# A change to a kernel

A Trainium2 kernel in Tile for eight cores. Each change is traced through the code before it is run; then its result is given, and at the end why.

## The inputs

From the reference program:

~~~python
kernel_name = 'mk_seq_preln_d1_jaxref_r8_6ce528'
_drawn_inputs = setup_float32
def setup_float32(seed: int=0):
    np.random.seed(seed)
    _w = jnp.asarray
    def _L0_attn_setup():
        import jax, jax.numpy as jnp
        import numpy as np
        key = jax.random.key(0)
        ks = jax.random.split(key, 5)
        B, S, D = (1, 512, 256)
        H, Dh = (16, 128)
        scale = 1.0 / np.sqrt(D).astype(np.float32)
        return {'x': jax.random.normal(ks[0], (B, S, D), dtype=jnp.float32), 'W_K': jax.random.normal(ks[1], (H, Dh, D), dtype=jnp.float32) * scale, 'W_Q': jax.random.normal(ks[2], (H, Dh, D), dtype=jnp.float32) * scale, 'W_V': jax.random.normal(ks[3], (H, Dh, D), dtype=jnp.float32) * scale, 'W_O': jax.random.normal(ks[4], (D, H * Dh), dtype=jnp.float32) * scale}
    _L0_attn_in = _L0_attn_setup()
    def _L0_ffn_setup():
        import jax, jax.numpy as jnp
        import numpy as np
        EPS = 1e-08
        def _quantize(w):
            gamma = jnp.mean(jnp.abs(w))
            return jnp.clip(jnp.round(w / (gamma + EPS)), -1.0, 1.0)
        def _bitlinear(x, w):
            return jnp.matmul(x, _quantize(w).T)
        key = jax.random.key(0)
        k1, k2, k3, k4 = jax.random.split(key, 4)
        d, h = (256, 704)
        x = jax.random.normal(k1, (4, 256, d), dtype=jnp.float32)
        w1 = jax.random.normal(k2, (h, d), dtype=jnp.float32)
        w2 = jax.random.normal(k3, (h, d), dtype=jnp.float32)
        w3 = jax.random.normal(k4, (d, h), dtype=jnp.float32)
        return {'x': x, 'w1': w1, 'w2': w2, 'w3': w3}
    _L0_ffn_in = _L0_ffn_setup()
    _d = {'L0_attn_x': _L0_attn_in['x'], 'L0_attn_W_K': _L0_attn_in['W_K'], 'L0_attn_W_Q': _L0_attn_in['W_Q'], 'L0_attn_W_V': _L0_attn_in['W_V'], 'L0_attn_W_O': _L0_attn_in['W_O'], 'L0_ffn_w1': _L0_ffn_in['w1'], 'L0_ffn_w2': _L0_ffn_in['w2'], 'L0_ffn_w3': _L0_ffn_in['w3']}
    _x0 = _d['L0_attn_x']
    _d['L0_attn_x'] = jax.random.normal(jax.random.fold_in(jax.random.key(0), 1), (4, 1024, 256), dtype=_x0.dtype)
    del _x0
    return _d
def setup_float32(seed=0):
    import zlib
    import numpy as np
    out = dict(_drawn_inputs(seed))
    spreads = {}
    factors = {}
    for name, (base, spread) in spreads.items():
        noise = np.random.default_rng([zlib.crc32(name.encode()), seed]).standard_normal(out[name].shape)
        drawn = base * np.exp(spread * noise) if base else spread * noise
        out[name] = jnp.asarray(drawn.astype(out[name].dtype))
    for name, factor in factors.items():
        out[name] = (out[name] * factor).astype(out[name].dtype)
    return out
def setup_inputs():
    return {k: jnp.asarray(v).astype(jnp.bfloat16) for k, v in setup_float32(0).items()}
~~~

## The kernel

This version passes the check below.

~~~python
from concourse import mybir
import concourse.bass as bass
from concourse.libnrt import (
    PhysicalAddress,
    get_dma_mask_from_physical,
    logical_to_physical_core_id,
)
BF = mybir.dt.bfloat16
F32 = mybir.dt.float32
ACTF = mybir.ActivationFunctionType
OP = mybir.AluOpType
AX = mybir.AxisListType
POOL = mybir.EngineType.Pool
GROUP = [list(range(8))]
def input_shard_spec():
    return {
        "L0_attn_x": (("core_a", "core_b"), None, None),
        "L0_attn_W_K": ("hbm", None, None),
        "L0_attn_W_Q": ("hbm", None, None),
        "L0_attn_W_V": ("hbm", None, None),
        "L0_attn_W_O": (None, "hbm"),
    }
def route(arm, rank):
    logical = arm.logical - arm.logical % 8 + rank
    phys = logical_to_physical_core_id(logical, arm.node_id_4, trn_type="TRN2")
    pa = PhysicalAddress.from_phys(phys, node_id=arm.node_id_4)
    return pa.pnc, pa.rid, get_dma_mask_from_physical(arm.pa.phys, phys)
def bits(mask, n=16):
    out = 0
    for e in range(16):
        if mask >> e & 1 and n:
            out |= 1 << e
            n -= 1
    return out
def popcount(mask):
    return bin(mask).count("1")
class Plan:
    HOP = 0.18
    def __init__(self, psum):
        self.tasks, self.done, self.now = [], {}, 0.0
        self.free = dict(act=0.0, dve=0.0, pool=0.0)
        self.held = {k: [0.0] * n for k, n in psum.items()}
    def add(self, name, fn, pe=0.0, after=(), chain=(), psum=None, bufs=1):
        self.tasks.append((name, fn, pe, after, chain, psum, bufs))
    def ready(self, task):
        name, fn, pe, after, chain, psum, bufs = task
        if any(a not in self.done for a in after):
            return None
        at = max([self.done[a] for a in after], default=0.0)
        if psum:
            at = max(at, *self.held[psum][:bufs])
        return at
    def emit(self, task):
        name, fn, pe, after, chain, psum, bufs = task
        at = max(self.now, self.ready(task)) if pe else self.ready(task)
        if pe:
            self.now = at + pe
            at = self.now
        picks, first = [], None
        for step in chain:
            ends = {e: max(at + self.HOP, self.free.get(e, 0.0)) + us for e, us in step.items()}
            e = min(ends, key=ends.get)
            self.free[e] = at = ends[e]
            first = at if first is None else first
            if len(step) > 1:
                picks.append(e)
        if psum:
            self.held[psum] = self.held[psum][bufs:] + [first + self.HOP] * bufs
        self.done[name] = at + self.HOP
        fn(*picks)
    def run(self):
        while self.tasks:
            best = None
            for task in sorted(self.tasks, key=lambda t: t[2] > 0):
                at = self.ready(task)
                if at is None:
                    continue
                if at <= self.now:
                    best = (at, task)
                    break
                if best is None or at < best[0] - 1e-9:
                    best = (at, task)
            assert best, [t[0] for t in self.tasks]
            self.tasks.remove(best[1])
            self.emit(best[1])
def kernel(tc, ins, outs):
    nc = tc.nc
    x, wk, wq, wv, wo = (ins["L0_attn_" + k] for k in ("x", "W_K", "W_Q", "W_V", "W_O"))
    w1, w2, w3 = (ins["L0_ffn_" + k] for k in ("w1", "w2", "w3"))
    out = outs[0]
    H = 8
    HID = 704
    KO = [0, 128, 256, 384, 512, 576]
    PE = mybir.EngineType.PE
    DVE = mybir.EngineType.DVE
    ACT = mybir.EngineType.Activation
    SC = 1.0 / float(128.0) ** 0.5
    with (
        tc.sbuf_pool(name="const", bufs=1) as cp,
        tc.sbuf_pool(name="work", bufs=2) as wp,
        tc.sbuf_pool(name="probs", bufs=30) as pp,
        tc.psum_pool(name="ps_s", bufs=4) as ps_s,
        tc.psum_pool(name="ps_z", bufs=2) as ps_z,
        tc.psum_pool(name="ps_m", bufs=2) as ps_m,
    ):
        xs = cp.tile([128, 8, 256], BF, name="xs")
        xv = x[0].rearrange("(t p) d -> p t d", p=128)
        for i in range(4):
            eng = nc.sync if i % 2 == 0 else nc.scalar
            eng.dma_start(out=xs[:, 2 * i : 2 * i + 2, :], in_=xv[:, 2 * i : 2 * i + 2, :])
        wqT = cp.tile([128, 2, H * 128], BF, name="wqT")
        wkT = cp.tile([128, 2, H * 128], BF, name="wkT")
        wvT = cp.tile([128, 2, H * 128], BF, name="wvT")
        woT = cp.tile([128, H, 256], BF, name="woT")
        w1T = cp.tile([128, 2, HID], BF, name="w1T")
        w2T = cp.tile([128, 2, HID], BF, name="w2T")
        w3T = cp.tile([128, 6, 256], BF, name="w3T")
        for src, dst in ((wq, wqT), (wk, wkT), (wv, wvT)):
            nc.sync.dma_start(out=dst[:], in_=src.rearrange("h p d -> (h p) d"), transpose=True)
        nc.sync.dma_start(out=w1T[:], in_=w1[:, :], transpose=True)
        nc.sync.dma_start(out=w2T[:], in_=w2[:, :], transpose=True)
        nc.sync.dma_start(out=w3T[:, 0:5, :], in_=w3[:, 0:640], transpose=True)
        nc.sync.dma_start(out=w3T[:, 5, :], in_=w3[:, 576:704], transpose=True)
        nc.sync.dma_start(out=woT[:], in_=wo[:, :], transpose=True)
        par_s = nc.sync.partition_id() % 2
        par_pe = []
        xo = cp.tile([128, 4, 256], BF, name="xo")
        xmv = x[0].rearrange("(c h p) d -> h p c d", h=2, p=128)
        nc.sync.dma_start(
            out=xo[:], in_=xmv[bass.ds(1 - par_s, 1), :, :, :].rearrange("o p c d -> (o p) c d")
        )
        ident = cp.tile([128, 128], BF, name="ident")
        nc.gpsimd.memset(ident[:], 1.0)
        nc.gpsimd.affine_select(
            out=ident[:], in_=ident[:], pattern=[[-1, 128]], compare_op=OP.is_equal,
            fill=0.0, base=0, channel_multiplier=1,
        )
        tri = cp.tile([128, 2, 128], BF, name="tri")
        nc.gpsimd.memset(tri[:], 1.0)
        nc.gpsimd.affine_select(
            out=tri[:], in_=tri[:], pattern=[[0, 2], [1, 128]], compare_op=OP.is_ge, fill=0.0, base=0,
            channel_multiplier=-1,
        )
        ones_f = cp.tile([128, 128], F32, name="ones_f")
        nc.vector.memset(ones_f[:], 1.0)
        epsc = cp.tile([128, 1], F32, name="epsc")
        nc.vector.memset(epsc[:], 1e-5)
        mhalf = cp.tile([128, 2], F32, name="mhalf")
        nc.vector.memset(mhalf[:], -0.5)
        warm = cp.tile([128, 512], BF, name="warm")
        nc.vector.memset(warm[:], 0.5)
        qk = cp.tile([128, H, 2, 1024], BF, name="qk")
        V = cp.tile([128, 8, H, 130], BF, name="V")
        nc.gpsimd.memset(V[:, :, :, 128:130], 1.0)
        xT = cp.tile([128, 2, 1024], BF, name="xT")
        xh = cp.tile([128, 8, 256], BF, name="xh")
        gat = cp.tile([128, 4, 8, 256], BF, name="gat")
        recv = cp.tile([128, 4, 256], F32, name="recv")
        send = cp.tile([128, 4, 256], F32, name="send")
        def heat(n):
            p = ps_z.tile([128, 512], F32, name="heat", tag="z")
            for _ in range(n):
                nc.tensor.matmul(p[:], warm[:, 0:128], warm[:], start=True, stop=True)
        late = []
        def stats_of(a):
            st = wp.tile([128, 6], F32, name="st", tag="st", bufs=8)
            nc.vector.bn_stats(st[:], a)
            return st[:]
        def stats(src, dst):
            sts = [wp.tile([128, 6], F32, name="st", tag="st", bufs=8) for _ in src]
            for st, a in zip(sts, src):
                nc.vector.bn_stats(st[:], a)
            for st, b in zip(sts, dst):
                nc.vector.bn_aggr(b, st[:])
        def normalize(dst, src, mv, rs):
            nc.vector.tensor_scalar(
                out=dst, in0=src, scalar1=mv[:, 0:1], scalar2=rs, op0=OP.subtract, op1=OP.mult
            )
        mv1 = cp.tile([128, 8, 2], F32, name="mv1")
        ve1 = cp.tile([128, 8], F32, name="ve1")
        rs1 = cp.tile([128, 8], F32, name="rs1")
        nb1 = cp.tile([128, 8], F32, name="nb1")
        def ln_stats(i):
            ts = range(2 * i, 2 * i + 2)
            stats([xs[:, t, :] for t in ts], [mv1[:, t, :] for t in ts])
        def ln_pow(i):
            sl = slice(2 * i, 2 * i + 2)
            nc.vector.tensor_scalar(out=ve1[:, sl], in0=mv1[:, sl, 1], scalar1=1e-5, scalar2=None, op0=OP.add)
            nc.gpsimd.tensor_tensor(out=rs1[:, sl], in0=ve1[:, sl], in1=mhalf[:], op=OP.pow)
        def ln_sqrt(i):
            sl = slice(2 * i, 2 * i + 2)
            nc.scalar.activation(ve1[:, sl], mv1[:, sl, 1], ACTF.Sqrt, bias=epsc[:])
        def ln_rec(i):
            sl = slice(2 * i, 2 * i + 2)
            nc.vector.reciprocal(rs1[:, sl], ve1[:, sl])
        def ln_apply(i):
            t = 2 * i + 1
            if i >= 2:
                for t in (2 * i, 2 * i + 1):
                    normalize(xh[:, t, :], xs[:, t, :], mv1[:, t, :], rs1[:, t : t + 1])
                return
            nc.vector.scalar_tensor_tensor(
                out=nb1[:, t : t + 1], in0=mv1[:, t, 0:1], scalar=-1.0, in1=rs1[:, t : t + 1], op0=OP.mult,
                op1=OP.mult,
            )
            nc.scalar.activation(
                xh[:, t, :], xs[:, t, :], ACTF.Identity, scale=rs1[:, t : t + 1], bias=nb1[:, t : t + 1]
            )
            t = 2 * i
            normalize(xh[:, t, :], xs[:, t, :], mv1[:, t, :], rs1[:, t : t + 1])
        def ln_transpose(i, eng="dve"):
            pt = ps_m.tile([128, 2, 2, 128], BF, name="pt", tag="m")
            for t in range(2):
                for c in range(2):
                    nc.tensor.transpose(pt[:, c, t, :], xh[:, 2 * i + t, c * 128 : c * 128 + 128], ident[:])
            evac(eng, xT[:, :, 256 * i : 256 * i + 256].rearrange("p c (t q) -> p c t q", t=2), pt[:])
        def evac(eng, o, i):
            if eng == "act":
                nc.scalar.copy(o, i)
            else:
                nc.vector.tensor_copy(o, i)
        early = {}
        def proj_half(p, h, i):
            ts = slice(256 * i, 256 * i + 256)
            for c in range(2):
                nc.tensor.matmul(
                    p[:, ts], wqT[:, c, h * 128 : h * 128 + 128], xT[:, c, ts], start=c == 0, stop=c == 1
                )
        def proj_early(h):
            early[h, 0, 0] = ps_s.tile([128, 512], F32, name="p", tag="s")
            proj_half(early[h, 0, 0], h, 0)
        def proj_qk(h, w, half, eng):
            ts, hs = slice(512 * half, 512 * half + 512), slice(h * 128, h * 128 + 128)
            if (h, w, half) in early:
                p = early[h, w, half]
                proj_half(p, h, 1)
            else:
                p = ps_s.tile([128, 512], F32, name="p", tag="s")
                for c in range(2):
                    nc.tensor.matmul(p[:], (wqT, wkT)[w][:, c, hs], xT[:, c, ts], start=c == 0, stop=c == 1)
            evac(eng, qk[:, h, w, ts], p[:])
            if (h, w, half) == PAR_AT:
                par_pe.append(nc.tensor.partition_id() % 2)
        PAR_AT = (3, 0, 0)
        def proj_v(t, g, eng):
            p = ps_s.tile([128, 512], F32, name="p", tag="s")
            for c in range(2):
                nc.tensor.matmul(
                    p[:], xT[:, c, t * 128 : t * 128 + 128], wvT[:, c, g * 512 : g * 512 + 512],
                    start=c == 0, stop=c == 1,
                )
            evac(eng, V[:, t, g * 4 : g * 4 + 4, 0:128], p[:].rearrange("p (h e) -> p h e", h=4))
        rz = cp.tile([128, 4, H, 2, 1], F32, name="rz")
        zTs = [cp.tile([128, H, 256], BF, name=f"zT{c}") for c in range(4)]
        where = {}
        znorm = {}
        def scores(c, h, g, eng=None):
            q0, j0 = c * 256, 2 * g
            w = 384 if g == c else 512
            s = ps_s.tile([128, 512], F32, name="s", tag="s")
            e = pp.tile([128, 512], BF, name="e", tag="e")
            for i in range(2):
                skip = 128 if g == c and i else 0
                nc.tensor.matmul(
                    s[:, 256 * i : 256 * i + 256 - skip],
                    qk[:, h, 1, (j0 + i) * 128 : (j0 + i) * 128 + 128],
                    qk[:, h, 0, q0 + skip : q0 + 256], start=True, stop=True,
                )
                where[c, h, j0 + i] = (e, 256 * i, q0 + skip)
            nc.scalar.activation(e[:, 0:w], s[:, 0:w], ACTF.Exp, scale=SC)
            if g == c:
                d = e[:].rearrange("p (i q) -> p i q", i=2)[:, :, 0:128]
                if eng == "pool":
                    nc.gpsimd.affine_select(
                        out=d, in_=d, pattern=[[0, 2], [1, 128]], compare_op=OP.is_ge, fill=0.0, base=0,
                        channel_multiplier=-1,
                    )
                else:
                    nc.vector.tensor_tensor(out=d, in0=d, in1=tri[:], op=OP.mult)
        def values(c, h):
            q0 = c * 256
            if h % 2 == 0:
                znorm[c, h // 2] = wp.tile([128, 2, 2, 128], BF, name="zn", tag="zn", bufs=3)
            zn = znorm[c, h // 2]
            z = ps_z.tile([128, 2, 130], F32, name="z", tag="z")
            for t in range(2):
                n = 2 * c + t + 1
                for j in range(n):
                    e, off, qs = where[c, h, j]
                    o = off + q0 + t * 128 - qs
                    nc.tensor.matmul(
                        z[:, t, 0:129], e[:, o : o + 128], V[:, j, h, 0:129], start=j == 0, stop=j == n - 1
                    )
            nc.vector.reciprocal(rz[:, c, h, :, :], z[:, :, 128:129])
            nc.vector.tensor_tensor(
                out=zn[:, h % 2, :, :], in0=z[:, :, 0:128], in1=rz[:, c, h, :, :].to_broadcast([128, 2, 128]),
                op=OP.mult,
            )
        def flip(c, hp, eng, heads=(0, 1)):
            zn = znorm[c, hp]
            n = len(heads)
            pool, tag = (ps_s, "s") if n == 1 else (ps_m, "m")
            pt = pool.tile([128, n, 2, 128], BF, name="pt", tag=tag)
            for i, hh in enumerate(heads):
                for t in range(2):
                    nc.tensor.transpose(pt[:, i, t, :], zn[:, hh, t, :], ident[:])
            h = 2 * hp + heads[0]
            evac(eng, zTs[c][:, h : h + n, :], pt[:].rearrange("p a t q -> p a (t q)"))
        rows = {}
        def out_rows(c, w, heads=range(H)):
            off = (par_pe[0] if w else 1 - par_pe[0]) * 128
            if heads[0] == 0:
                rows[c, w] = ps_m.tile([128, 256], F32, name="po", tag="m")
            for h in heads:
                nc.tensor.matmul(
                    rows[c, w][:], zTs[c][:, h, bass.ds(off, 128)], woT[:, h, :], start=h == 0, stop=h == H - 1
                )
        def out_theirs(c, first=0):
            out_rows(c, 0, range(first, H))
            nc.vector.tensor_tensor(out=send[:, c, :], in0=rows[c, 0][:], in1=xo[:, c, :], op=OP.add)
        mine = {}
        def out_mine(c, first=0):
            out_rows(c, 1, range(first, H))
            if c < 3:
                mine[c] = cp.tile([128, 256], F32, name=f"mine{c}")
                nc.vector.tensor_copy(mine[c][:], rows[c, 1][:])
            else:
                mine[c] = rows[c, 1]
        sums = cp.tile([128, 4], F32, name="sums")
        nc.vector.memset(sums[:], 0.0)
        wviews = [w[:].rearrange("p c n -> p (c n)") for w in (w1T, w2T, w3T)]
        th = cp.tile([128, 2, 3], F32, name="th")
        junk = cp.tile([128, 6 * 256], BF, name="junk")
        def quant_scale(i, eng):
            v = (wviews[0], wviews[1], wviews[2][:, 0:1280], wviews[2][64:128, 1280:1536])[i]
            p, n = v.shape
            acc = sums[128 - p : 128, i : i + 1]
            if eng == "act":
                nc.scalar.activation(junk[128 - p : 128, 0:n], v, ACTF.Abs, accum_out=acc)
            else:
                nc.vector.reduce_sum(out=acc, in_=v, axis=AX.X, apply_absolute_value=True)
        def quant_join():
            nc.vector.tensor_tensor(out=sums[:, 2:3], in0=sums[:, 2:3], in1=sums[:, 3:4], op=OP.add)
        def quant_total():
            tot = ps_m.tile([128, 3], F32, name="tot", tag="m")
            nc.tensor.matmul(tot[:], ones_f[:], sums[:, 0:3], start=True, stop=True)
            for i, sgn in enumerate((0.5, -0.5)):
                nc.vector.tensor_scalar(
                    out=th[:, i, :], in0=tot[:], scalar1=sgn / (HID * 256.0), scalar2=sgn * 1e-8,
                    op0=OP.mult, op1=OP.add,
                )
        low = [cp.tile([128, 6 * 256], BF, name=f"low{i}") for i in range(3)]
        def quant_low(i):
            v = wviews[i]
            nc.vector.tensor_scalar(
                out=low[i][:, 0 : v.shape[1]], in0=v, scalar1=th[:, 1, i : i + 1], scalar2=None, op0=OP.is_lt
            )
        def quant_high(i):
            v = wviews[i]
            nc.vector.tensor_scalar(out=v, in0=v, scalar1=th[:, 0, i : i + 1], scalar2=None, op0=OP.is_gt)
        def quant_sub(i, k, eng):
            v = wviews[i]
            n = v.shape[1] // 2
            sl = slice(k * n, k * n + n)
            (nc.gpsimd if eng == "pool" else nc.vector).tensor_tensor(
                out=v[:, sl], in0=v[:, sl], in1=low[i][:, sl], op=OP.subtract
            )
        ff = {}
        def ffn_stats(c):
            x1 = wp.tile([128, 256], F32, name="x1", tag="x1")
            nc.vector.tensor_tensor(out=x1[:], in0=mine[c][:], in1=recv[:, c, :], op=OP.add)
            mv = wp.tile([128, 2], F32, name="mv", tag="mv")
            rs = wp.tile([128, 1], F32, name="rs", tag="rs")
            stats([x1[:]], [mv[:]])
            ve = wp.tile([128, 1], F32, name="ve", tag="ve")
            nc.vector.tensor_scalar(out=ve[:], in0=mv[:, 1:2], scalar1=1e-5, scalar2=None, op0=OP.add)
            nc.gpsimd.tensor_tensor(out=rs[:], in0=ve[:], in1=mhalf[:, 0:1], op=OP.pow)
            ff[c] = [x1, mv, rs]
        def ffn_norm(c):
            x1, mv, rs = ff[c]
            xn = wp.tile([128, 256], BF, name="xn", tag="xn")
            normalize(xn[:], x1[:], mv, rs[:])
            ff[c] = [x1, xn]
        def ffn_flip(c):
            xn = ff[c][1]
            pt = ps_m.tile([128, 2, 128], BF, name="pt2", tag="m")
            for d in range(2):
                nc.tensor.transpose(pt[:, d, :], xn[:, d * 128 : d * 128 + 128], ident[:])
            xnT = wp.tile([128, 2, 128], BF, name="xnT", tag="xnT")
            nc.vector.tensor_copy(xnT[:], pt[:])
            ff[c].append(xnT)
        def ffn_up(c, half):
            ffn_mm(c, half)
            ffn_gate(c, half)
        def ffn_mm(c, half):
            xnT = ff[c][2]
            if half == 0:
                ff[c].append(wp.tile([128, 6, 128], BF, name="hid", tag="hid"))
                ff[c].append(wp.tile([128, 6, 128], BF, name="sg", tag="sg"))
            sg = ff[c][4]
            n = 2 if half else 4
            hp = [ps_s.tile([128, 4, 128], F32, name=f"hp{i}", tag="s") for i in range(2)]
            for dst, wT in zip(hp, (w1T, w2T)):
                for k in range(n):
                    o = KO[4 * half + k]
                    for d in range(2):
                        nc.tensor.matmul(
                            dst[:, k, :], wT[:, d, o : o + 128], xnT[:, d, :], start=d == 0, stop=d == 1
                        )
            hs = slice(4 * half, 4 * half + n)
            nc.scalar.activation(sg[:, hs, :], hp[0][:, 0:n, :], ACTF.Tanh, scale=0.5)
            ups[c, half] = hp[1]
        ups = {}
        def ffn_gate(c, half):
            hid, sg = ff[c][3:5]
            n = 2 if half else 4
            hs = slice(4 * half, 4 * half + n)
            nc.vector.scalar_tensor_tensor(
                out=hid[:, hs, :], in0=sg[:, hs, :], scalar=1.0, in1=ups[c, half][:, 0:n, :], op0=OP.add, op1=OP.mult
            )
        def ffn_down(c):
            ffn_sum(c)
            ffn_out(c)
        def ffn_sum(c):
            x1, hid = ff[c][0], ff[c][3]
            y = ps_m.tile([128, 256], F32, name="y", tag="m")
            for k in range(6):
                nc.tensor.matmul(y[:], hid[:, k, :], w3T[:, k, :], start=k == 0, stop=k == 5)
            ff[c].append(y)
        def ffn_out(c):
            x1, y = ff[c][0], ff[c][-1]
            nc.vector.scalar_tensor_tensor(
                out=gat[:, c, 0, :], in0=y[:], scalar=0.5, in1=x1[:], op0=OP.mult, op1=OP.add
            )
        fine = cp.tile([128, 4 * H * 2], F32, name="fine")
        okc = cp.tile([128, 1], F32, name="okc")
        okall = cp.tile([128, 8, 1], F32, name="okall")
        badi = cp.tile([1, 1], mybir.dt.int32, name="badi")
        def count_fine():
            v = rz[:].rearrange("p c h t o -> p (c h t o)")
            nc.vector.tensor_scalar(out=fine[:], in0=v, scalar1=1e-12, scalar2=None, op0=OP.is_ge)
            nc.vector.scalar_tensor_tensor(
                out=fine[:], in0=v, scalar=1e12, in1=fine[:], op0=OP.is_le, op1=OP.mult
            )
            nc.vector.reduce_sum(out=okc[:], in_=fine[:], axis=AX.X)
        def count_bad():
            tot = ps_m.tile([128, 8], F32, name="okt", tag="m")
            nc.tensor.matmul(tot[:], ones_f[:], okall[:].rearrange("p r o -> p (r o)"), start=True, stop=True)
            got = cp.tile([1, 1], F32, name="got")
            nc.vector.reduce_sum(out=got[:], in_=tot[0:1, :], axis=AX.X)
            nc.vector.tensor_scalar(
                out=badi[:], in0=got[:], scalar1=-1.0, scalar2=8.0 * 128 * 64, op0=OP.mult, op1=OP.add
            )
        def exact(h, t):
            n = 128 * (t + 1)
            sc = wp.tile([128, 1024], F32, name="sc", tag="sc", bufs=1)
            for k in range(0, n, 512):
                m = min(n, k + 512)
                s = ps_s.tile([128, 512], F32, name="s", tag="s")
                nc.tensor.matmul(
                    s[:, 0 : m - k], qk[:, h, 0, t * 128 : t * 128 + 128], qk[:, h, 1, k:m], start=True, stop=True
                )
                nc.vector.tensor_copy(sc[:, k:m], s[:, 0 : m - k])
            nc.gpsimd.affine_select(
                out=sc[:, n - 128 : n], in_=sc[:, n - 128 : n], pattern=[[-1, 128]],
                compare_op=OP.is_ge, fill=-1e10, base=0, channel_multiplier=1,
            )
            top = wp.tile([128, 1], F32, name="top", tag="top")
            nc.vector.reduce_max(out=top[:], in_=sc[:, 0:n], axis=AX.X)
            nc.vector.tensor_scalar(out=top[:], in0=top[:], scalar1=-SC, scalar2=None, op0=OP.mult)
            e = wp.tile([128, 1024], BF, name="ex", tag="ex", bufs=1)
            nc.scalar.activation(e[:, 0:n], sc[:, 0:n], ACTF.Exp, scale=SC, bias=top[:])
            eT = wp.tile([128, 1024], BF, name="eT", tag="eT", bufs=1)
            z = ps_z.tile([128, 2, 130], F32, name="z", tag="z")
            for j in range(t + 1):
                pt = ps_m.tile([128, 128], BF, name="pe", tag="m")
                nc.tensor.transpose(pt[:], e[:, j * 128 : j * 128 + 128], ident[:])
                nc.vector.tensor_copy(eT[:, j * 128 : j * 128 + 128], pt[:])
            for j in range(t + 1):
                nc.tensor.matmul(
                    z[:, 0, 0:129], eT[:, j * 128 : j * 128 + 128], V[:, j, h, 0:129], start=j == 0, stop=j == t
                )
            nc.vector.reciprocal(top[:], z[:, 0, 128:129])
            zn = wp.tile([128, 128], BF, name="zx", tag="zx")
            nc.vector.tensor_scalar(out=zn[:], in0=z[:, 0, 0:128], scalar1=top[:], scalar2=None, op0=OP.mult)
            pt = ps_m.tile([128, 128], BF, name="pe", tag="m")
            nc.tensor.transpose(pt[:], zn[:], ident[:])
            nc.vector.tensor_copy(zTs[t // 2][:, h, t % 2 * 128 : t % 2 * 128 + 128], pt[:])
        ov = out.rearrange("b (c h p) d -> b c p h d", h=2, p=128)
        line = []
        def send_exchange(c, arm):
            pid, rid, mask = route(arm, (arm.logical % 8) ^ 1)
            line[0].remote_dma(
                recv[:, c, :], send[:, c, :], remote_sem=line[1][c],
                pid=pid, routing_id=rid, dma_engine_mask=bits(mask),
            )
            line[0].wait_inc(line[1][c], popcount(bits(mask)), acquire=[recv[:, c, :]])
        def send_gather(c, arm):
            me = arm.logical % 8
            sets = line[2][c]
            if me:
                pid, rid, mask = route(arm, 0)
                line[0].remote_dma(
                    gat[:, c, me, :], gat[:, c, 0, :], remote_sem=sets[me * len(sets) // 8],
                    pid=pid, routing_id=rid, dma_engine_mask=bits(mask),
                )
            else:
                need = [0] * len(sets)
                for r in range(1, 8):
                    logical = arm.logical - arm.logical % 8
                    src = logical_to_physical_core_id(logical + r, arm.node_id_4, trn_type="TRN2")
                    need[r * len(sets) // 8] += popcount(bits(get_dma_mask_from_physical(src, arm.pa.phys)))
                w = 8 // len(sets)
                for k, n in enumerate(need):
                    line[0].wait_inc(sets[k], n, acquire=[gat[:, c, w * k : w * k + w, :]])
        def talk(xc, gc):
            for arm in tc.SwitchCoreId([POOL]):
                if xc is not None:
                    send_exchange(xc, arm)
                if gc is not None:
                    send_gather(gc, arm)
            if gc is not None:
                for b in range(4):
                    (nc.scalar if b % 2 and gc == 3 else nc.sync).dma_start(
                        out=ov[b, gc], in_=gat[:, gc, 2 * b : 2 * b + 2, :]
                    )
        with tc.manual_schedule(engines={PE, DVE, ACT, POOL}):
            heat(9)
            ln_stats(0)
            ln_sqrt(0)
            for t in (2, 3):
                bn = stats_of(xs[:, t, :])
                late.append((mv1[:, t, :], bn))
            ln_rec(0)
            ln_apply(0)
            for dst, bn in late:
                nc.vector.bn_aggr(dst, bn)
            ln_sqrt(1)
            ln_rec(1)
            ln_apply(1)
            nc.scalar.activation(epsc[:], mhalf[:, 0:1], ACTF.Exp)
            ln_transpose(0)
            heat(3)
            ln_transpose(1)
            for h in range(3):
                proj_early(h)
            ln_stats(2)
            ln_pow(2)
            ln_stats(3)
            ln_pow(3)
            ln_apply(2)
            ln_apply(3)
            nc.gpsimd.memset(gat[:, :, 1:8, :].bitcast(F32), 0.0)
        plan = Plan(dict(s=4, z=2, m=2))
        F = lambda f, *a: (lambda *picks: f(*a, *picks))
        OUT = dict(dve=0.593, act=0.478)
        def p_qk(h, half):
            for w in range(2):
                plan.add(
                    f"qk{w}{h}{half}", F(proj_qk, h, w, half), 0.263 if (h, w, half) in early else 0.526, [f"x{half}", f"w{w}"], [OUT], "s"
                )
        def p_v(t, g):
            plan.add(f"v{t}{g}", F(proj_v, t, g), 0.526, [f"x{t // 4}", "w2"], [OUT], "s")
        def p_attn(c, h):
            for g in range(c, -1, -1):
                n = 384 if g == c else 512
                chain = [dict(act=0.051 + 0.833e-3 * n)]
                if g == c:
                    chain.append(dict(pool=0.4, dve=0.25))
                plan.add(
                    f"s{c}{h}{g}", F(scores, c, h, g), n / 1950,
                    [f"qk0{h}{c // 2}", f"qk1{h}{c // 2}"] + [f"qk1{h}0"], chain, "s",
                )
            plan.add(
                f"z{c}{h}", F(values, c, h), 0.066 * (4 * c + 3),
                (["u20"] if (c, h) == (3, 7) else []) + [f"s{c}{h}{g}" for g in range(c + 1)] + [f"v{t}{h // 4}" for t in range(2 * c + 2)],
                [dict(dve=0.2), dict(dve=0.335)], "z",
            )
            if (c, h // 2) == (3, 3):
                plan.add(
                    f"f33{'ab'[h % 2]}", lambda eng: flip(c, 3, eng, (h % 2,)), 0.132,
                    [f"z{c}{h}", "o0" if h % 2 else "z37"], [dict(dve=0.2, act=0.27)], "s",
                )
            elif h % 2:
                plan.add(
                    f"f{c}{h // 2}", F(flip, c, h // 2), 0.264, [f"z{c}{h - 1}", f"z{c}{h}"],
                    [dict(dve=0.331, act=0.478)], "m",
                )
        def p_out(c, gc=None):
            flips = [f"f{c}{k}" for k in range(4)]
            plan.add(f"t{c}", F(out_theirs, c), 1.05, flips + ["wo"], [dict(dve=0.335)], "m")
            plan.add(f"e{c}", F(talk, c, gc), 0, [f"t{c}"] + ([f"d{gc}"] if gc is not None else []), [dict(pool=1.0)])
            plan.add(f"m{c}", F(out_mine, c), 1.05, flips + ["wo"], [dict(dve=0.335)], "m")
        def p_norm(c):
            plan.add(
                f"r{c}", F(ffn_stats, c), 0, [f"e{c}", f"m{c}"],
                [dict(dve=0.335), dict(dve=0.335), dict(dve=0.08), dict(dve=0.08), dict(pool=0.6)],
            )
            plan.add(f"n{c}", F(ffn_norm, c), 0, [f"r{c}"], [dict(dve=0.33)])
            plan.add(f"b{c}", F(ffn_flip, c), 0.132, [f"n{c}"], [dict(dve=0.25)], "m")
        def p_ffn(c):
            for half in range(2):
                plan.add(
                    f"u{c}{half}", F(ffn_up, c, half), 0.54 if half else 1.06, [f"b{c}", "q0", "q1"],
                    [dict(act=0.27 if half else 0.48), dict(dve=0.33 if half else 0.6)], "s", 2,
                )
            plan.add(
                f"d{c}", F(ffn_down, c), 0.79, [f"u{c}0", f"u{c}1", "q2"],
                [dict(dve=0.335)], "m",
            )
        def p_scale():
            for i in range(4):
                us = dict(act=1.35, dve=1.55) if i < 3 else dict(act=0.36, dve=0.335)
                plan.add(f"a{i}", F(quant_scale, i), 0, ["ffw", f"z1{3 + i}"], [us])
            plan.add("az", lambda: nc.vector.memset(w3T[0:64, 5, :], 0.0), 0, ["a3"], [dict(dve=0.1)])
            plan.add("aj", quant_join, 0, [f"a{i}" for i in range(4)], [dict(dve=0.07)])
            plan.add("th", F(quant_total), 0.1, ["aj"], [dict(dve=0.4)], "m")
        def p_quant(i):
            plan.add(f"l{i}", F(quant_low, i), 0, ["th", f"z2{2 * i}"], [dict(dve=0.56)])
            plan.add(f"h{i}", F(quant_high, i), 0, [f"l{i}", f"z2{2 * i + 1}"], [dict(dve=0.56)])
            for k in range(2):
                plan.add(f"s{i}{k}", F(quant_sub, i, k), 0, [f"h{i}"], [dict(pool=1.6, dve=0.5)])
            plan.add(f"q{i}", lambda: None, 0, [f"s{i}{k}" for k in range(2)])
        with tc.manual_schedule(engines={PE, DVE, ACT}):
            with tc.collective(
                replica_groups=GROUP, shared_outs=[recv[:], gat[:], okall[:]], sems=10
            ) as cc:
                line[:] = cc, cc.sems[0:4], [[g] for g in cc.sems[4:7]] + [cc.sems[7:9]]
                plan.done.update(x0=0.0, x2=3.3, w0=0.0, w1=1.4, w2=3.4, ffw=14.0, wo=20.0)
                p_qk(0, 0)
                p_qk(1, 0)
                plan.free.update(dve=3.3, act=0.0, pool=6.0)
                for t in range(4):
                    p_v(t, 0)
                p_qk(2, 0)
                p_qk(3, 0)
                for i in (2, 3):
                    plan.add(f"lt{i}", F(ln_transpose, i), 0.264, ["x2"], [dict(dve=0.331, act=0.478)], "m")
                plan.add("x1", lambda: None, 0, ["lt2", "lt3"])
                for h in range(4):
                    p_attn(0, h)
                    p_attn(1, h)
                for t in range(4):
                    p_v(t, 1)
                for h in range(4, 8):
                    p_qk(h, 0)
                for h in range(4, 8):
                    p_attn(0, h)
                    p_attn(1, h)
                for t in range(4, 8):
                    p_v(t, 0)
                for h in range(4):
                    p_qk(h, 1)
                p_scale()
                p_attn(2, 0)
                p_attn(2, 1)
                p_out(0)
                p_quant(0)
                p_attn(2, 2)
                p_attn(2, 3)
                p_out(1)
                p_quant(1)
                for t in range(4, 8):
                    p_v(t, 1)
                for h in range(4, 8):
                    p_qk(h, 1)
                p_norm(0)
                p_quant(2)
                p_attn(2, 4)
                p_attn(2, 5)
                p_norm(1)
                p_ffn(0)
                p_attn(2, 6)
                p_attn(2, 7)
                p_ffn(1)
                p_attn(3, 0)
                p_attn(3, 1)
                p_out(2, 0)
                for h in range(2, 5):
                    p_attn(3, h)
                plan.add("g1", F(talk, None, 1), 0, ["e2"], [dict(pool=3.0)])
                p_norm(2)
                for h in range(5, 8):
                    p_attn(3, h)
                plan.add(
                    "o0", F(out_rows, 3, 0, range(6)), 0.79, ["f30", "f31", "f32", "b2", "d1", "z37", "f33a"], [dict(none=0)], "m"
                )
                plan.add(
                    "u20", F(ffn_up, 2, 0), 1.06, ["b2", "z35"], [dict(act=0.48), dict(dve=0.6)], "s", 2
                )
                plan.run()
                out_theirs(3, 6)
                talk(3, None)
                out_mine(3)
                ffn_mm(2, 1)
                heat(4)
                ffn_stats(3)
                ffn_gate(2, 1)
                ffn_norm(3)
                ffn_sum(2)
                ffn_flip(3)
                ffn_out(2)
                talk(None, 2)
                count_fine()
                ffn_up(3, 0)
                ffn_up(3, 1)
                ffn_down(3)
                cc.remote_dma_broadcast_einops(
                    okall[:], okc[:], remote_sem=cc.sems[9], repeat="R p f -> S p R f"
                )
                cc.wait_inc(cc.sems[9], 16, acquire=[okall[:]])
                count_bad()
                talk(None, 3)
        bad = nc.values_load(badi[0:1, 0:1], min_val=0, max_val=8 * 128 * 64)
        with tc.If(bad > 0):
            for t in range(8):
                for h in range(H):
                    exact(h, t)
            with tc.collective(replica_groups=GROUP, shared_outs=[recv[:], gat[:]], sems=9) as cc:
                line[:] = cc, cc.sems[0:4], [[g] for g in cc.sems[4:7]] + [cc.sems[7:9]]
                for c in range(4):
                    out_theirs(c)
                    talk(c, None)
                    out_mine(c)
                    ffn_stats(c)
                    ffn_norm(c)
                    ffn_flip(c)
                    ffn_up(c, 0)
                    ffn_up(c, 1)
                    ffn_down(c)
                    talk(None, c)
~~~

## The check

Each version is built for the chip and then run in the instruction-level simulator with its race detector on. The run must end, and the outputs must be finite and agree with the reference within bounds. A version can fail by a data race, a semaphore race, a deadlock, NaN or inf, wrong values, a read of memory that it has not written, or a refusal by the build. The simulator fills memory that was never written with NaN and refuses most reads of bytes that still belong to an earlier tile. Tile gives a tile its slot at its first write; tiles of one tag take their slots in the order in which the code first writes them, while other ready work may be reordered; a deadlock over slots is found when the kernel is built. The race detector takes semaphore waits and drains, with what follows from them, as order. Queue order serves between TensorE's matmuls and transposes, except in the row-tile case below; on another engine it does not order a compute instruction's write after an earlier compute instruction's read, whatever the distance. It also counts as data races, when nothing orders them, two engines on one PSUM bank and 32-partition quadrant, reads included; two matmuls from different row tiles of one tiling mode into one bank and quadrant; and two Pool instructions in which different Q7 cores both read or both write the same 16 partitions, the cores being counted from each operand's start partition. A wait on an engine's compute instruction covers its earlier compute instructions. Most reads of SBUF or PSUM bytes last written under another tensor's name are refused, padding included.

## Change 1, to the kernel above

~~~diff
--- before.py
+++ after.py
@@ -604,10 +604,8 @@
                     f"u{c}{half}", F(ffn_up, c, half), 0.54 if half else 1.06, [f"b{c}", "q0", "q1"],
                     [dict(act=0.27 if half else 0.48), dict(dve=0.33 if half else 0.6)], "s", 2,
                 )
-            plan.add(
-                f"d{c}", F(ffn_down, c), 0.79, [f"u{c}0", f"u{c}1", "q2"],
-                [dict(dve=0.335)], "m",
-            )
+            if c == 0:
+                plan.add("d0", F(ffn_down, 0), 0.79, ["u00", "u01", "q2"], [dict(dve=0.335)], "m")
         def p_scale():
             for i in range(4):
                 us = dict(act=1.35, dve=1.55) if i < 3 else dict(act=0.36, dve=0.335)
@@ -678,12 +676,11 @@
                 p_out(2, 0)
                 for h in range(2, 5):
                     p_attn(3, h)
-                plan.add("g1", F(talk, None, 1), 0, ["e2"], [dict(pool=3.0)])
                 p_norm(2)
                 for h in range(5, 8):
                     p_attn(3, h)
                 plan.add(
-                    "o0", F(out_rows, 3, 0, range(6)), 0.79, ["f30", "f31", "f32", "b2", "d1", "z37", "f33a"], [dict(none=0)], "m"
+                    "o0", F(out_rows, 3, 0, range(6)), 0.79, ["f30", "f31", "f32", "b2", "z37", "f33a"], [dict(none=0)], "m"
                 )
                 plan.add(
                     "u20", F(ffn_up, 2, 0), 1.06, ["b2", "z35"], [dict(act=0.48), dict(dve=0.6)], "s", 2
@@ -692,10 +689,13 @@
                 out_theirs(3, 6)
                 talk(3, None)
                 out_mine(3)
+                ffn_sum(1)
                 ffn_mm(2, 1)
-                heat(4)
+                heat(1)
                 ffn_stats(3)
                 ffn_gate(2, 1)
+                ffn_out(1)
+                talk(None, 1)
                 ffn_norm(3)
                 ffn_sum(2)
                 ffn_flip(3)
~~~

### Trace

1. The diff, hunk by hunk.
- `p_ffn`: the planned task `d{c}` is kept only for c = 0. Task `d1` (`ffn_down(1)`: a `ps_m` tile of tag "m", a write to `gat[:, 1, 0, :]`) leaves the plan.
- Task `g1` (`talk(None, 1)`: gather semaphore set `line[2][1]` and output rows of chunk 1) leaves the plan.
- `o0` loses its predecessor `d1`; it allocates `rows[3, 0]` in tag "m".
- Tail: `ffn_sum(1)` is put after `out_mine(3)`, `heat(4)` becomes `heat(1)` (tag "z"), and `ffn_out(1)` and `talk(None, 1)` go after `ffn_gate(2, 1)`. Touched: tag "m" (2 banks), `ff[1]` tiles `x1` and `hid` of pool "work" (`bufs=2`), and `gat[:, 1]`.

2. Can the planner still finish? `Plan.run` asserts if a task waits on a name that never finishes. The names removed are `d1` and `g1`. `d1` was named only in `o0`, which drops it, and `g1` by nobody. In `p_out(2, 0)`, gc = 0 asks for `d0`, which is still added by `p_ffn(0)`. `p_ffn` is called for 0 and 1 only, so the planner completes. Tasks `u10` and `u11` remain, so `ff[1]` holds x1, xn, xnT, hid and sg when the tail begins.

3. Operands of the moved `ffn_sum(1)`. It reads `hid` of chunk 1, written by `ffn_gate(1, 0)` and `ffn_gate(1, 1)` during the plan, and `w3T`. The old `d1` named "q2" for `w3T`; `plan.run()` empties the task list, so the quantising of `w3T` has been issued before the tail. Its data dependency is tracked anyway. `ff[1].append(y)` puts y last, and `ffn_out(1)` takes `ff[1][-1]`, so the index is right.

4. PSUM tag "m", two slots. Order of first writes in the tail, up to `pt2` of chunk 3: `rows[3, 0]` (in `o0`), `rows[3, 1]`, y of chunk 1, y of chunk 2, `pt2` of chunk 3. Does y1 get a bank? It takes the one of `rows[3, 0]`, whose last reader is the add into `send[:, 3, :]` in `out_theirs(3, 6)`, earlier on VectorE. y2 takes the bank of `rows[3, 1]`, read as `mine[3]` by the add in `ffn_stats(3)`; that add does not wait for y2. `pt2` takes y1's bank, freed by `ffn_out(1)`, which stands before `ffn_flip(3)`. By this tag alone there is no cycle, provided `ffn_stats(3)` can run.

5. `hid` and `sg`, two slots each. Chunk 2's `hid` is first written at `u20`, in the slot of chunk 0, whose last reader is `ffn_sum(0)` inside `d0`. `u20` follows `b2`, `n2`, `r2`, `e2`, and `e2` names `d0`. Chunk 3's `hid` is first written in `ffn_up(3, 0)`, and its slot is that of chunk 1, freed by `ffn_sum(1)`, much earlier on TensorE. This tag is served in order.

6. `x1`, the other tile that `ff[1]` keeps. The line is `x1 = wp.tile([128, 256], F32, name="x1", tag="x1")`; it carries no `bufs=`, and `wp` is `tc.sbuf_pool(name="work", bufs=2)`. So there are two slots. First writes, in code order:
- chunk 0 by `r0`, slot 0;
- chunk 1 by `r1`, slot 1;
- chunk 2 by `r2`, slot 0, after chunk 0's last reader `ffn_out(0)` in `d0`, which precedes `e2` and thus `r2`;
- chunk 3 by `ffn_stats(3)` in the tail.

When does chunk 1's x1 become free? Its last reader is `ffn_out(1)`: `in1=x1[:]` in `scalar_tensor_tensor` with `out=gat[:, c, 0, :]`. Before the change that ran inside `d1`, a task of the plan, so it stood ahead of the whole tail. After the change the tail reads:

`ffn_stats(3)`, `ffn_gate(2, 1)`, `ffn_out(1)`.

Chunk 2's x1 is no help: its last reader is `ffn_out(2)`, further down still.

7. At `ffn_stats(3)`, then, slot 0 holds x1 of chunk 2 (reader pending: `ffn_out(2)`) and slot 1 holds x1 of chunk 1 (reader pending: `ffn_out(1)`). The first instruction of `ffn_stats(3)`, `nc.vector.tensor_tensor(out=x1[:], in0=mine[c][:], in1=recv[:, c, :], op=OP.add)`, needs a third slot. Could the two readers be moved ahead of it? All three are `nc.vector` instructions, and the block is `tc.manual_schedule(engines={PE, DVE, ACT})`, so VectorE keeps the order of the code. `ffn_out(1)` comes behind that add on the same engine. The add waits for a slot that only a later instruction of its own engine releases. That closes into a cycle, on every core and for every timing.

8. Is the cycle perhaps broken by chunk 1 having been released in some other way? `ffn_norm(1)` and the statistics also read x1, but a release depends on all accessors of the tile, and `ffn_out(1)` is one of them. `ff[1][0]` is still the same tile object; nothing copies it to a constant tile the way `mine[c]` has its own storage in `cp`. There is no way out.

9. Other places, briefly. mv, rs, ve and xn of chunk 3 take the slots of chunk 1, whose last readers are `ffn_norm(1)` and `ffn_flip(1)`, both in the plan. `heat(1)` writes one "z" tile, complete in itself, and `late` plays no part. `talk(None, 1)` uses `cc.sems[5]`, untouched by the others, with its counts unchanged, and its sends follow the write of `gat[:, 1, 0, :]`. The fallback under `tc.If` calls everything chunk by chunk, where `ffn_down(c)` ends before `ffn_stats(c + 1)`.

10. Weighing. The semaphores, the "m" banks, `hid` and the planner names hold. The single fault is the tag "x1": two slots, three live tiles at `ffn_stats(3)`, with the releasing read issued later on the same in-order engine. It does not depend on any schedule, and nothing runs before it is found, since slots are allotted when the kernel is built. The forecast is a deadlock over slots, reported by the build.

Verdict before the run: it deadlocks (chance of passing: 3 in 100).

### Result

The version deadlocked.

~~~text
concourse.bass_interp.DeadlockException: Deadlock detected!
Tile x1_6287 (needed by I-6288, InstTensorTensor from kernel.py::371) is waiting for a slot of tag 'x1' (without tag= or offset=, a tile's tag is its name) of pool 'work' (bufs=2); all of that tag's slots are held by x1_3003, x1_4927.
Tile y_6818 (needed by I-6819, InstMatmult from kernel.py::428) is waiting for a slot of tag 'm' of pool 'ps_m' (bufs=2); all of that tag's slots are held by po_6258, y_6267.
If the tiles on a line above must be live at the same time, raise bufs= for their tag or give some of them another tag.
Core 0, ins I-6292, InstBNStats from kernel.py::172 deadlocked waiting for instruction I-6288, InstTensorTensor from kernel.py::371 to complete in instruction I-6292
Core 0, ins I-6293, InstBNStatsAggregate from kernel.py::174 deadlocked waiting for instruction I-6292, InstBNStats from kernel.py::172 to complete in instruction I-6293
Core 0, ins I-6295, InstTensorScalarPtr from kernel.py::376 deadlocked waiting for instruction I-6293, InstBNStatsAggregate from kernel.py::174 to complete in instruction I-6295
Core 0, ins I-6296, InstTensorTensor from kernel.py::377 deadlocked waiting for instruction I-6295, InstTensorScalarPtr from kernel.py::376 to complete in instruction I-6296
Core 0, ins I-6297, InstTensorScalarPtr from kernel.py::418 deadlocked waiting for instruction I-6295, InstTensorScalarPtr from kernel.py::376 to start in instruction I-6297
Core 0, ins I-6298, InstTensorScalarPtr from kernel.py::432 deadlocked waiting for instruction I-6297, InstTensorScalarPtr from kernel.py::418 to start in instruction I-6298
Core 0, ins I-6299, BassTileSwitchBlock from kernel.py::517 deadlocked waiting for instruction I-6298, InstTensorScalarPtr from kernel.py::432 to complete in instruction I-6299
Core 0, ins I-6812, InstDMACopy from kernel.py::524 deadlocked waiting for instruction I-6806, InstRemoteWaitInc from kernel.py::515 to complete in instruction I-6812
[cut]
~~~

## Trying a fix

Steps 6 and 7 found it: x1_6287, needed by I-6288, is chunk 3's, and x1_3003 and x1_4927 fill both slots of 'work'. y_6818 is chunk 2's y, held up behind that add, which reads po_6258. A third x1 slot keeps the moved order.

~~~diff
--- before.py
+++ after.py
@@ -368,5 +368,5 @@
         ff = {}
         def ffn_stats(c):
-            x1 = wp.tile([128, 256], F32, name="x1", tag="x1")
+            x1 = wp.tile([128, 256], F32, name="x1", tag="x1", bufs=3)
             nc.vector.tensor_tensor(out=x1[:], in0=mine[c][:], in1=recv[:, c, :], op=OP.add)
             mv = wp.tile([128, 2], F32, name="mv", tag="mv")
~~~

With three slots chunk 3's x1 takes chunk 0's, whose last reader ran in d0 before e2. The add then runs, frees po_6258, and y of chunk 2 gets its bank; pt2 follows ffn_out(1). The slot costs 1 KiB per partition, on a total of roughly 200,000 bytes against about 212,992. The remaining risk is that total, or a fault in the later gather of chunk 1, whose semaphore and counts are unchanged. Chance of passing: 91 in 100.

The patched version passed the check.

The run confirms that a third "x1" slot is enough for the moved order, on the check alone, since the patched version was not run on a chip. "hid" and "sg" kept two slots and passed. The patch cures the fault, adds no order and gives up no part of the change, only 1 KiB per partition. The code shows no other tag to mend. The forecast's total of roughly 200,000 bytes was not reported by the run.

## Why change 1 failed

The rule comes from the check and the message: a tile waits at its first write until a slot of its tag is free, and a slot is free only after the last use of the tile in it. In the first kernel two slots sufficed because `d1` was a task of the plan, so chunk 1's `ffn_out(1)` stood ahead of the whole tail on VectorE, whose order `tc.manual_schedule(engines={PE, DVE, ACT})` fixes.

On a chip. The build stops while the instructions are being ordered, so no program exists and nothing reaches a chip.

The trace in hindsight. The trace's forecast was right, and steps 6 and 7 decided it.

One small slip, in step 9: "mv, rs, ve and xn of chunk 3 take the slots of chunk 1, whose last readers are `ffn_norm(1)` and `ffn_flip(1)`". For `ve` the last reader is the `OP.pow` instruction inside `ffn_stats(1)`. That is earlier still, so the conclusion stands.

Step 4's finding that tag "m" makes no cycle by itself fits: in the patched version its two banks were enough once the add had a slot. Step 5 is borne out as well, since the patched version passed with two slots each for `hid` and `sg`.

To carry over. When the last read of a pooled tile is moved later in a hand-ordered engine stream, count that tag's live tiles at each later first write, and check that the read freeing a slot does not stand behind that write, in the order of one engine or through waits between engines.
